# A change to a kernel

A Trainium2 kernel in raw Bass. Each change is traced through the code before it is run; then its result is given, and at the end why.

## The inputs

From the reference program:

~~~python
kernel_name = 'mk_conv_preact_d2_conv_nchw256_r2_3f93f1'
~~~

The reference program's inputs, by name, type and shape:

~~~text
x: float32 [2, 128, 32, 32]
L0_conv_Wq: float32 [8, 16, 16]
L0_conv_bq: float32 [8, 16]
L0_conv_Wk: float32 [8, 16, 16]
L0_conv_bk: float32 [8, 16]
L0_conv_Wv: float32 [8, 16, 16]
L0_conv_bv: float32 [8, 16]
L0_conv_Wp: float32 [8, 16, 16]
L0_conv_bp: float32 [8, 16]
L1_conv_conv_w: float32 [128, 1, 7, 7]
L1_conv_conv_b: float32 [128]
L1_conv_ln_g: float32 [128]
L1_conv_ln_b: float32 [128]
L1_conv_w1: float32 [128, 512]
L1_conv_b1: float32 [512]
L1_conv_w2: float32 [512, 128]
L1_conv_b2: float32 [128]
~~~

## The kernel

This version passes the check below. Parts that the changes do not touch are left out, as marked.

~~~python
from contextlib import ExitStack
import concourse.bass as bass
from concourse import mybir
F32 = mybir.dt.float32
BF16 = mybir.dt.bfloat16
ACT = mybir.ActivationFunctionType
ALU = mybir.AluOpType
AX = mybir.AxisListType
P = 128
B = 2
HEADS, D = 8, 16
SIDE = 32
N = SIDE * SIDE
T = B * HEADS
NT = N // P
HALF = N // 2
PARTS = 3
# ... lines 18 to 21 left out
SCALE = float(D) ** -0.5
VW = 32
PR = 4
KS = 7
PAD = KS // 2
WIDE = SIDE + 2 * PAD
PADDED = WIDE * WIDE
SHIFTS = 4
CG = P // SHIFTS
GROUPS = P // CG
SPAN = 2
# ... lines 33 to 41 stand in the diff
C_TAPS = C_MASK + CG
C_CONV = C_TAPS + TAPS
C_COLS = C_CONV + KS * KS
(V_BQ, V_BK, V_BP, V_CB, V_G, V_B, V_B2, V_B1) = range(C_COLS, C_COLS + 8)
C_END = V_B1 + FC
MIDDLE = T // 4 + 1
# ... lines 48 to 53 stand in the diff
        def sem(name):
            return ctx.enter_context(nc.semaphore(name))
        xs = sb("xs", [P, B, N])
        xn = sb("xn", [P, B, N])
        w = sb("w", [P, C_END])
# ... lines 59 to 62 left out
        ks = sb("ks", [P, T * N], BF16)
        va = sb("va", [P, T * NT * VW])
        pr = sb("pr", [P, PR, N])
# ... lines 66 to 73 left out
        ot = sb("ot", [P, NT, T * D])
        oc = sb("oc", [P, B, N])
        x1 = xs
        xpad = sb("xpad", [P, PADDED + SHIFTS])
        xr = sb("xr", [P, GROUPS, PADDED + SHIFTS])
# ... lines 79 to 86 stand in the diff
        warm = sb("warm", [P, HALF], BF16)
        b1s = sb("b1s", [P, FC])
        w1s = sb("w1s", [P, HID])
        w1g = sb("w1g", [P, HID])
        w2s = sb("w2s", [P, FC, P])
        ps = ctx.enter_context(nc.psum_tensor("ps", [P, 8, HALF], F32))
        sm = [ps[:, 2 * i:2 * i + 2, :].rearrange("p a n -> p (a n)") for i in range(2)]
        st = [ps[:, 4 + i, :] for i in range(2)]
        pv = ps[:, 6, :]
        mi = ps[:, 7, :]
# ... lines 97 to 99 left out
        acc = [spare[:, b * N:(b + 1) * N] for b in range(B)]
        acc_pool = spare[:, 2 * N:3 * N]
        product = spare[:, 3 * N:4 * N]
        y = [rest[:, b, :] for b in range(B)]
        whole = part[:, :, :, :].rearrange("p i n c -> p (i n c)").bitcast(F32)
        yc = [whole[:, b * N:(b + 1) * N] for b in range(B)]
# ... lines 106 to 117 stand in the diff
        ones = w[:, C_ONES:C_ONES + P]
        spreadm = ones
        def vec(c, n=1):
# ... lines 121 to 128 stand in the diff
            if full not in made:
                made[full] = sem(full)
            return made[full]
        s_ready = sem("s_ready")
        max_done = sem("max_done")
# ... lines 134 to 140 left out
        u_ready = sem("u_ready")
        ot_ready = sem("ot_ready")
        rd_ready = sem("rd_ready")
        ot_done = sem("ot_done")
        block = ctx.enter_context(nc.Block())
        def later(t, n):
# ... lines 147 to 154 stand in the diff
            nc.vector.bn_aggr(chan[:, :], stats[:, :]).then_inc(S("gn_chan"), 1)
            v.wait_ge(S("gn_mean"), n + 1)
            v.wait_ge(S("gn_chan"), n + 1)
            nc.vector.tensor_copy(mean[:, :], mi[:, 2 * n:2 * n + 1]).then_inc(S("gn_mean2"), 1)
            v.wait_ge(S("gn_mean2"), n + 1)
            nc.vector.tensor_tensor(dev[:, :], chan[:, 0:1], mean[:, :], ALU.subtract).then_inc(S("gn_dev"), 1)
            v.wait_ge(S("gn_dev"), n + 1)
            nc.vector.scalar_tensor_tensor(out=spread[:, :], in0=dev[:, :], scalar=dev[:, 0:1], in1=chan[:, 1:2],
                                           op0=ALU.mult, op1=ALU.add).then_inc(S("gn_spread"), 1)
# ... lines 164 to 173 stand in the diff
            nc.tensor.matmul(mi[:, 2 * n:2 * n + 1], group, chan[:, 0:1], start=True, stop=True).then_inc(S("gn_mean"), 1)
            t.wait_ge(S("gn_spread"), n + 1)
            nc.tensor.matmul(mi[:, 2 * n + 1:2 * n + 2], group, spread[:, :], start=True, stop=True)\
                .then_inc(S("gn_var"), 1)
        def gn_pool(g, n):
            ve, rs = gn_tiles[n][4:6]
            g.wait_ge(S("gn_ve"), n + 1)
            nc.gpsimd.tensor_tensor(rs[:, :], ve[:, :], power[:, 0:1], ALU.pow).then_inc(S("gn_rstd"), 1)
        @block.sync
        def _(sp):
# ... lines 184 to 189 left out
            def fetch_stack(b, lo, hi, done):
                for n in range(PARTS):
                    for i, (order, dst) in enumerate(((Q_ORDER, qs), (K_ORDER, ks))):
                        sp.wait_ge(S(f"sent{i}{n}", b), 16)
                        for g in range(STACK // D):
                            if order[g] == n:
                                sp.dma_start(
                                    dst[g * D:(g + 1) * D, (b * HEADS + lo) * N:(b * HEADS + hi) * N]
                                    .rearrange("d (h n) -> d h n", n=N),
                                    parts_dram[i, b, n, lo:hi].rearrange("h d n -> d h n")).then_inc(done, 16)
            sp.dma_start(xs[:, 0, :], x[0]).then_inc(S("x", 0), 16)
            sp.dma_start(w[:, :], wpack).then_inc(S("w"), 16)
            sp.dma_start(xs[:, 1, :], x[1]).then_inc(S("x", 1), 16)
            sp.dma_start(bv[:, :], bvrow).then_inc(S("bv"), 16)
            sp.dma_start(ks[STACK:ROWS, :], ones3).then_inc(S("kones"), 16)
            send_parts(0)
            fetch_stack(0, 0, 2, S("stack_first"))
            fetch_stack(0, 2, HEADS, S("stack", 0))
            sp.dma_start(w1s[:, :], w1).then_inc(S("w12"), 16)
            sp.dma_start(w2s[:, :, :], w2.rearrange("(f p) c -> p f c", p=P)).then_inc(S("w12"), 16)
            def row_max(s, r):
                sp.wait_ge(mt_done, s + 1)
                sp.dma_start(qs[STACK:ROWS, bass.ds(s * N, N)].rearrange("r (i p) -> r i p", p=P),
                             mrows[:, r, :]).then_inc(s_mrow[r], 16)
            row_max(0, 0)
            row_max(1, 1)
            send_parts(1)
            fetch_stack(1, 0, HEADS, S("stack", 1))
            with sp.Fori(1, T // 2) as pair:
# ... lines 219 to 235 stand in the diff
            nc.gpsimd.memset(zeros[:, :], 0.0).then_inc(S("power"), 1)
            nc.gpsimd.memset(warm[:, :], 0.0).then_inc(S("warm"), 1)
# ... lines 238 to 240 left out
            g.wait_ge(S("power"), 2)
            g.wait_ge(S("w"), 16)
            nc.gpsimd.tensor_copy(idb[:, :], ident).then_inc(S("idb"), 1)
            for b in range(B):
                gn_pool(g, b)
            nc.gpsimd.memset(xpad[:, :], 0.0).then_inc(S("xpad0"), 1)
# ... lines 247 to 250 left out
            def split_max(s, r):
                if later(s, 2):
                    g.wait_ge(mt_ready, s - 1)
                g.wait_ge(max_done, NT * s + NT)
                hi, mid, lo = (mparts[:, r, n * NT:(n + 1) * NT] for n in range(PARTS))
                nc.gpsimd.tensor_tensor(hi, zeros[:, :], mx[:, r, :], ALU.subtract).then_inc(m_step, 1)
                g.wait_ge(m_step, 5 * s + 1)
                nc.gpsimd.tensor_tensor(mres[:, r, :], mx[:, r, :], hi, ALU.add).then_inc(m_step, 1)
                g.wait_ge(m_step, 5 * s + 2)
                nc.gpsimd.tensor_tensor(mid, zeros[:, :], mres[:, r, :], ALU.subtract).then_inc(m_step, 1)
                g.wait_ge(m_step, 5 * s + 3)
                nc.gpsimd.tensor_tensor(mlast[:, r, :], mres[:, r, :], mid, ALU.add).then_inc(m_step, 1)
                g.wait_ge(m_step, 5 * s + 4)
# ... lines 264 to 302 stand in the diff
            nc.scalar.activation(loaded[:, :], zeros[:, 0:1], ACT.Exp).then_inc(S("loaded"), 1)
            a.wait_ge(S("w"), 16)
            a.wait_ge(S("va0"), 2)
            for b in range(B):
                for i in range(2):
# ... lines 308 to 310 left out
                    nc.scalar.activation(part[:, i, 0, :], sm[i], ACT.Identity, bias=vec(V_BQ + i)).then_inc(S(f"part{i}0", b), 1)
                a.wait_ge(S("projv", b), 1)
                for c in range(2):
                    for j in range(4):
                        last = nc.scalar.activation(
# ... lines 316 to 318 left out
                last.then_inc(S("va", b), 1)
            def copy_max(s, r):
# ... lines 321 to 323 left out
                nc.scalar.activation(mrows[:, r, :], mt, ACT.Copy).then_inc(mt_done, 1)
            def copy_u(t, r):
                a.wait_ge(pv_done, NT * t + NT)
# ... lines 327 to 334 stand in the diff
                            a.wait_ge(pv_done, NT * t + (j - PR + 1))
                        nc.scalar.activation(pr[:, j % PR, c * HALF:(c + 1) * HALF], st[c], ACT.Exp,
                                             scale=SCALE).then_inc(exp_done, 1)
                    if j == 0 and later(t, 1):
                        copy_u(t - 1, 1 - r)
                    if j == 3 and not last:
                        copy_max(t + 1, 1 - r)
            def finish(b):
                a.wait_ge(S("ot_T", b), 1)
                nc.scalar.activation(oc[:, b, :], sm[0], ACT.Copy).then_inc(S("oc", b), 1)
            copy_max(0, 0)
            head(0, 0)
            head(1, 1)
            with a.Fori(1, MIDDLE) as pair:
                head(2 * pair, 0)
                head(2 * pair + 1, 1)
# ... lines 351 to 371 stand in the diff
                for i in range(2):
                    v.wait_ge(S(f"proj{i}", b), 1)
                    v.wait_ge(S(f"part{i}0", b), 1)
                    nc.vector.scalar_tensor_tensor(out=rest[:, i, :], in0=sm[i], scalar=vec(V_BQ + i),
                                                   in1=part[:, i, 0, :], op0=ALU.add, op1=ALU.subtract)\
                        .then_inc(S(f"rest{i}", b), 1)
            def split_parts(b):
# ... lines 379 to 383 left out
                for i in range(2):
                    v.wait_ge(S(f"part{i}1", b), 1)
                    if b:
                        v.wait_ge(S(f"sent{i}2", b - 1), 16)
# ... lines 388 to 397 stand in the diff
                if i == 0 and later(s, 2):
                    v.wait_ge(m_step, 5 * s - 5)
                nc.vector.tensor_reduce(mx[:, r, i:i + 1], sm[i % 2], AX.X, ALU.max).then_inc(max_done, 1)
            def normalise(t, r):
                v.wait_ge(ot_ready, t + 1)
                nc.vector.reciprocal(rden[:, r, :, :], otp[:, :, :, D]).then_inc(rd_ready, 1)
                v.wait_ge(rd_ready, t + 1)
                nc.vector.tensor_tensor(
                    ot[:, :, bass.ds(t * D, D)].rearrange("p (q k) d -> p q k d", k=2),
                    otp[:, :, :, 0:D],
                    rden[:, r, :, :].rearrange("p q (k a) -> p q k a", a=1).broadcast_to([P, 4, 2, D]), ALU.mult).then_inc(ot_done, 1)
            def head(t, r, ahead=True):
                for i in range(NT):
                    if ahead:
                        maxima(t + 2, r, i)
                    if i == 5 and later(t, 1):
                        normalise(t - 1, 1 - r)
            def finish(b):
                v.wait_ge(S("projp", b), 1)
                nc.vector.scalar_tensor_tensor(out=x1[:, b, :], in0=sm[1], scalar=vec(V_BP), in1=xs[:, b, :],
# ... lines 418 to 452 stand in the diff
                maxima(1, 1, i)
            split_parts(1)
            head(0, 0)
            head(1, 1)
            with v.Fori(1, MIDDLE) as pair:
                head(2 * pair, 0)
                head(2 * pair + 1, 1)
            finish(0)
            for t in range(2 * MIDDLE, 2 * MIDDLE + 2):
                head(t, t % 2)
# ... lines 463 to 511 stand in the diff
                t_.wait_ge(S("xn", b), 1)
# ... lines 513 to 517 left out
                for i in range(2):
                    for c in range(2):
                        last = nc.tensor.matmul(sm[i][:, c * HALF:(c + 1) * HALF], vec(C_WQ + i * P, P),
                                                xn[:, b, c * HALF:(c + 1) * HALF], start=True, stop=True)
                    last.then_inc(S(f"proj{i}", b), 1)
                t_.wait_ge(S("bv"), 16)
                for j in range(NT):
                    o = st[j // 4][:, (j % 4) * P:(j % 4 + 1) * P]
                    nc.tensor.matmul(o, xn[:, b, j * P:(j + 1) * P], vec(C_WV, P), start=True, stop=False)
                    last = nc.tensor.matmul(o, ones[0:1, :], bv[:, :], start=False, stop=True)
# ... lines 528 to 539 left out
            def scores(s, i):
                if not (isinstance(s, int) and NT * s + i < 2):
                    t_.wait_ge(max_done, NT * s + (i - 1))
                for c in range(2):
                    last = nc.tensor.matmul(sm[i % 2][:, c * HALF:(c + 1) * HALF],
# ... lines 545 to 554 left out
            def turn_u(t, r):
                t_.wait_ge(u_ready, t + 1)
                t_.wait_ge(mt_done, T if isinstance(t, int) and t >= T - 2 else t + 3)
                if later(t, 1):
                    t_.wait_ge(ot_done, t)
                for i in range(2):
                    last = nc.tensor.transpose(mi[:, OT_AT + i * P:OT_AT + (i + 1) * P],
                                               u[:, r, i * P:(i + 1) * P], ident)
                last.then_inc(ot_ready, 1)
# ... lines 564 to 570 left out
            def times_v(t, r, j):
                if j == 0:
                    if later(t, 1):
                        t_.wait_ge(u_ready, t)
                t_.wait_ge(exp_done, 2 * NT * t + (2 * j + 2))
                for q in range(4):
                    last = nc.tensor.matmul(pv[q * VW:(q + 1) * VW, 0:2 * P], va[:, (t * NT + j) * VW:(t * NT + j + 1) * VW],
# ... lines 578 to 584 stand in the diff
                    scores_t(t, j)
                    if j:
                        times_v(t, r, j - 1)
                    if j == 2 and not last:
                        turn_max(t + 1, 1 - r)
                    if j == 5 and later(t, 1):
# ... lines 591 to 596 stand in the diff
                t_.wait_ge(max_done, NT * T if b else NT * (2 * MIDDLE + 2))
                for i in range(NT):
                    last = nc.tensor.transpose(
                        sm[0][:, i * P:(i + 1) * P],
                        ot[:, i, b * P:(b + 1) * P], ident)
                last.then_inc(S("ot_T", b), 1)
                t_.wait_ge(S("oc", b), 1)
                for c in range(2):
                    last = nc.tensor.matmul(sm[1][:, c * HALF:(c + 1) * HALF], vec(C_WP, P),
                                            oc[:, b, c * HALF:(c + 1) * HALF], start=True, stop=True)
                last.then_inc(S("projp", b), 1)
# ... lines 608 to 627 left out
            t_.wait_ge(S("x1", 0), 1)
            for t in range(2 * MIDDLE, 2 * MIDDLE + 2):
                head(t, t % 2)
            gn_pe(t_, B)
# ... lines 632 to 727 stand in the diff
    import concourse.bacc as bacc
# ... lines 729 to 738 left out
    centre = (eye - np.full((P, P), 1.0 / P, f32)).astype(f32)
# ... lines 740 to 769 left out
~~~

## The check

Each version is built for the chip and then run in the instruction-level simulator with its race detector on. The run must end, and the outputs must be finite and agree with the reference within bounds. A version can fail by a data race, a semaphore race, a deadlock, NaN or inf, wrong values, a read of memory that it has not written, or a refusal by the build. The simulator fills memory that was never written with NaN and refuses most reads of bytes that still belong to an earlier tile. The race detector takes semaphore waits and drains, with what follows from them, as order. Queue order serves between TensorE's matmuls and transposes, except in the row-tile case below; on another engine it does not order a compute instruction's write after an earlier compute instruction's read, whatever the distance. It also counts as data races, when nothing orders them, two engines on one PSUM bank and 32-partition quadrant, reads included; two matmuls from different row tiles of one tiling mode into one bank and quadrant; and two Pool instructions in which different Q7 cores both read or both write the same 16 partitions, the cores being counted from each operand's start partition. A wait on an engine's compute instruction covers its earlier compute instructions. Most reads of SBUF or PSUM bytes last written under another tensor's name are refused, padding included.

## Change 1, to the kernel above

~~~diff
--- before.py
+++ after.py
@@ -33,9 +33,11 @@
 TAPS = GROUPS * KS * SPAN
 HID = 4 * P
 FC = HID // P
-PE_ROWS = (4, 3)
-DVE_ROWS = (2, 3)
-POOL_ROWS = (1, 1)
+PE_ROWS = (4, 4)
+DVE_TAPS = (13, 14)
+POOL_TAPS = tuple(KS * KS - KS * PE_ROWS[b] - DVE_TAPS[b] for b in range(B))
+PIECES = ((0, 0, N), (1, 0, HALF), (1, HALF, N))
+TOP = SIDE // 2 + PAD
 GN_EPS = 1e-5
 LN_EPS = 1e-6
 (C_WQ, C_WK, C_WV, C_WP, C_ID, C_CENTRE, C_GROUP, C_MEAN, C_ONES, C_MASK) = range(0, 10 * P, P)
@@ -48,6 +50,7 @@
 OT_AT = 128
 def build(nc, x, wpack, bvrow, ones3, w1, w2, out):
     parts_dram = nc.dram_tensor("parts_dram", (2, B, PARTS, HEADS, D, N), BF16, kind="Internal").ap()
+    pad_dram = nc.dram_tensor("pad_dram", (B, P, PADDED + SHIFTS), F32, kind="Internal").ap()
     with ExitStack() as ctx:
         def sb(name, shape, dt=F32):
             return ctx.enter_context(nc.sbuf_tensor(name, shape, dt))
@@ -79,8 +82,8 @@
         wt = sb("wt", [P, TAPS, CG])
         gn_tiles = [[sb(f"gn{k}_{n}", [P, m]) for n, m in (("stats", 12), ("chan", 2), ("dev", 1), ("spread", 1), ("vareps", 1), ("rstd", 1), ("mean", 1))]
                     for k in range(2 * B)]
-        vareps = sb("vareps", [P, B, NT])
-        rstd = sb("rstd", [P, B, NT])
+        vareps = sb("vareps", [P, len(PIECES), NT])
+        rstd = sb("rstd", [P, len(PIECES), NT])
         zeros = sb("zeros", [P, NT])
         power = sb("power", [P, NT])
         loaded = sb("loaded", [P, 1])
@@ -106,12 +109,18 @@
         sq = y
         yn = xn
         diag = whole[:, B * N:(B + 1) * N]
-        hid = pr
+        hid = [ks[:, 0:HEADS * N].bitcast(F32).rearrange("p (f n) -> p f n", f=FC), pr]
         fin = [oc[:, b, :] for b in range(B)]
         lower = ps[:, 4:6, :].rearrange("p a n -> p (a n)")
-        conv_out = [sm[0], lower]
-        scale_out = [sm[0], lower]
+        conv_out = sm[0]
+        centred = sm[1]
         mlp_out = lower
+        def var_out(k):
+            return sm[0][:, 0:NT] if k == 0 else pv[:, NT * k:NT * k + tiles(k)]
+        def scale_out(k):
+            return sm[1] if k == 0 else mi
+        def tiles(k):
+            return (PIECES[k][2] - PIECES[k][1]) // P
         ident = w[:, C_ID:C_ID + P]
         centre = w[:, C_CENTRE:C_CENTRE + P]
         group = w[:, C_GROUP:C_GROUP + P]
@@ -121,8 +130,13 @@
             return w[:, c:c + n]
         def image(tile):
             return tile.rearrange("p (a c) -> p a c", c=SIDE)
-        def window(dy, dx):
-            return xpad[:, 0:PADDED].rearrange("p (a c) -> p a c", c=WIDE)[:, dy:dy + SIDE, dx:dx + SIDE]
+        def window(k, tap):
+            _, lo, hi = PIECES[k]
+            dy, dx = tap // KS, tap % KS
+            return xpad[:, 0:PADDED].rearrange("p (a c) -> p a c", c=WIDE)[
+                :, lo // SIDE + dy:hi // SIDE + dy, dx:dx + SIDE]
+        def weight(tap):
+            return w[:, C_CONV + tap:C_CONV + tap + 1]
         made = {}
         def S(name, b=None):
             full = name if b is None else f"{name}_{b}"
@@ -147,8 +161,8 @@
             return not isinstance(t, int) or t >= n
         def gn_dve(v, n, source, arrived, dest, done):
             stats, chan, dev, spread, ve, rs, mean = gn_tiles[n]
-            v.wait_ge(*arrived)
             for c in range(2):
+                v.wait_ge(*arrived(c))
                 nc.vector.bn_stats(stats[:, 6 * c:6 * c + 6],
                                    source[:, c * HALF:(c + 1) * HALF]).then_inc(S("gn_stats"), 1)
             v.wait_ge(S("gn_stats"), 2 * n + 2)
@@ -164,10 +178,14 @@
             v.wait_ge(S("gn_var"), n + 1)
             nc.vector.tensor_scalar(ve[:, :], mi[:, 2 * n + 1:2 * n + 2], GN_EPS, None, ALU.add).then_inc(S("gn_ve"), 1)
             v.wait_ge(S("gn_rstd"), n + 1)
-            if len(dest.shape) == 3:
-                source = source.rearrange("p (a c) -> p a c", c=SIDE)
-            nc.vector.tensor_scalar(dest, source, mean[:, 0:1], rs[:, 0:1],
-                                    ALU.subtract, ALU.mult).then_inc(done, 1)
+            if len(dest.shape) == 2:
+                nc.vector.tensor_scalar(dest, source, mean[:, 0:1], rs[:, 0:1],
+                                        ALU.subtract, ALU.mult).then_inc(done, 1)
+            else:
+                for c in range(2):
+                    rows = slice(c * SIDE // 2, (c + 1) * SIDE // 2)
+                    nc.vector.tensor_scalar(dest[:, rows, :], image(source)[:, rows, :], mean[:, 0:1], rs[:, 0:1],
+                                            ALU.subtract, ALU.mult).then_inc(done, 1)
         def gn_pe(t, n):
             _, chan, _, spread, _, _, _ = gn_tiles[n]
             t.wait_ge(S("gn_chan"), n + 1)
@@ -219,17 +237,26 @@
                 row_max(2 * pair, 0)
                 row_max(2 * pair + 1, 1)
             for b in range(B):
-                sp.wait_ge(S("xpad", b), 1)
-                if b:
-                    sp.wait_ge(S("conv", b - 1), 1)
-                for g in range(GROUPS):
+                ends = (0, TOP * WIDE, (SIDE + PE_ROWS[b] - 1) * WIDE)
+                for h in range(2):
+                    lo, hi = ends[h], ends[h + 1]
+                    sp.wait_ge(S("xpad", b), h + 1)
+                    sp.dma_start(pad_dram[b, :, lo + h * SHIFTS:hi + SHIFTS],
+                                 xpad[:, lo + h * SHIFTS:hi + SHIFTS]).then_inc(S(f"pad_sent{h}", b), 16)
+                for h in range(2):
+                    lo, hi = ends[h], ends[h + 1]
+                    sp.wait_ge(S(f"pad_sent{h}", b), 16)
+                    if b:
+                        sp.wait_ge(S("conv0", b - 1), 1)
+                        sp.wait_ge(S("conv1", b - 1), 1)
                     for s in range(SHIFTS):
-                        sp.dma_start(xr[s * CG:(s + 1) * CG, g, 0:PADDED],
-                                     xpad[g * CG:(g + 1) * CG, s:s + PADDED]).then_inc(S("rep", b), 16)
-            for b in range(B):
-                sp.wait_ge(S("fin", b), 1)
-                sp.dma_start(out[b], fin[b]).then_inc(S("out"), 16)
-            sp.wait_ge(S("out"), 16 * B)
+                        sp.dma_start(xr[s * CG:(s + 1) * CG, :, lo:hi],
+                                     pad_dram[b, :, lo + s:hi + s].rearrange("(g c) n -> c g n", c=CG))\
+                            .then_inc(S(f"rep{h}", b), 16)
+            for k, (b, lo, hi) in enumerate(PIECES):
+                sp.wait_ge(S("fin", k), 1)
+                sp.dma_start(out[b][:, lo:hi], fin[b][:, lo:hi]).then_inc(S("out"), 16)
+            sp.wait_ge(S("out"), 16 * len(PIECES))
         @block.gpsimd
         def _(g):
             nc.gpsimd.memset(power[:, :], -0.5).then_inc(S("power"), 1)
@@ -264,39 +291,47 @@
                 nc.gpsimd.tensor_tensor(lo, zeros[:, :], mlast[:, r, :], ALU.subtract).then_inc(m_step, 1)
             split_max(0, 0)
             split_max(1, 1)
-            made_taps = []
-            def conv_taps(b, n):
-                first = KS - POOL_ROWS[b]
-                for k in range(len(made_taps), min(len(made_taps) + n, POOL_ROWS[b] * KS)):
-                    dy, dx = first + k // KS, k % KS
-                    weight = w[:, C_CONV + dy * KS + dx:C_CONV + dy * KS + dx + 1]
+            def conv_taps(lo, hi):
+                for k in range(lo, min(hi, POOL_TAPS[0])):
+                    tap = KS * PE_ROWS[0] + DVE_TAPS[0] + k
                     if k == 0:
-                        g.wait_ge(S("xpad", b), 1)
-                        if b:
-                            g.wait_ge(S("acc", b - 1), 1)
-                        nc.gpsimd.tensor_scalar(image(acc_pool), window(dy, dx), weight, 0.0, ALU.mult, ALU.add)\
-                            .then_inc(S("pool_tap", b), 1)
+                        g.wait_ge(S("xpad", 0), 2)
+                        nc.gpsimd.tensor_scalar(image(acc_pool), window(0, tap), weight(tap), 0.0, ALU.mult, ALU.add)\
+                            .then_inc(S("pool_tap", 0), 1)
                     else:
-                        g.wait_ge(S("pool_tap", b), k)
-                        nc.gpsimd.tensor_scalar(image(product), window(dy, dx), weight, 0.0, ALU.mult, ALU.add)\
-                            .then_inc(S("pool_product", b), 1)
-                        g.wait_ge(S("pool_product", b), k)
-                        nc.gpsimd.tensor_tensor(acc_pool, acc_pool, product, ALU.add).then_inc(S("pool_tap", b), 1)
-                    made_taps.append(k)
+                        g.wait_ge(S("pool_tap", 0), k)
+                        nc.gpsimd.tensor_scalar(image(product), window(0, tap), weight(tap), 0.0, ALU.mult, ALU.add)\
+                            .then_inc(S("pool_product"), 1)
+                        g.wait_ge(S("pool_product"), k)
+                        nc.gpsimd.tensor_tensor(acc_pool, acc_pool, product, ALU.add).then_inc(S("pool_tap", 0), 1)
+            def add_products(h, lo, hi):
+                for k in range(max(lo, 1), min(hi, POOL_TAPS[1])):
+                    m = (POOL_TAPS[1] - 1) * h + k - 1
+                    g.wait_ge(S("act_product"), POOL_TAPS[1] * h + k + 1)
+                    if m:
+                        g.wait_ge(S("pool_tap", 1), m)
+                    half = acc_pool[:, h * HALF:(h + 1) * HALF]
+                    nc.gpsimd.tensor_tensor(half, half, product[:, m % 2 * HALF:(m % 2 + 1) * HALF], ALU.add)\
+                        .then_inc(S("pool_tap", 1), 1)
+            def ln_pow(k):
+                g.wait_ge(S("ln_ve", k), 1)
+                nc.gpsimd.tensor_tensor(rstd[:, k, 0:tiles(k)], vareps[:, k, 0:tiles(k)], power[:, 0:tiles(k)],
+                                        ALU.pow).then_inc(S("ln_rstd", k), 1)
             with g.Fori(1, MIDDLE + 2) as pair:
                 split_max(2 * pair, 0)
                 split_max(2 * pair + 1, 1)
             gn_pool(g, B)
             for s in (T - 2, T - 1):
                 split_max(s, s % 2)
-                conv_taps(0, 2)
-            conv_taps(0, KS * KS)
+                conv_taps(2 * (s - T + 2), 2 * (s - T + 3))
+            conv_taps(4, POOL_TAPS[0])
+            ln_pow(0)
             gn_pool(g, B + 1)
-            made_taps.clear()
-            conv_taps(1, KS * KS)
-            for b in range(B):
-                g.wait_ge(S("ln_ve", b), 1)
-                nc.gpsimd.tensor_tensor(rstd[:, b, :], vareps[:, b, :], power[:, :], ALU.pow).then_inc(S("ln_rstd", b), 1)
+            add_products(0, 0, POOL_TAPS[1])
+            add_products(1, 0, 4)
+            ln_pow(1)
+            add_products(1, 4, POOL_TAPS[1])
+            ln_pow(2)
         @block.scalar
         def _(a):
             a.wait_ge(S("power"), 2)
@@ -327,8 +362,10 @@
                 if later(t, 2):
                     a.wait_ge(ot_ready, t - 1)
                 nc.scalar.activation(u[:, r, :], pv[:, 0:2 * P], ACT.Copy).then_inc(u_ready, 1)
-            def head(t, r, last=False):
+            def head(t, r, last=False, middle=None):
                 for j in range(NT):
+                    if j == 4 and middle:
+                        middle()
                     for c in range(2):
                         a.wait_ge(st_ready, 2 * NT * t + (2 * j + c + 1))
                         if c == 0 and not (isinstance(t, int) and NT * t + j < PR):
@@ -351,21 +388,45 @@
             finish(0)
             for t in range(2 * MIDDLE, T - 2):
                 head(t, t % 2)
+            def ln_square(k):
+                b, lo, hi = PIECES[k]
+                a.wait_ge(S("centred", k), 1)
+                nc.scalar.activation(sq[b][:, lo:hi], centred[:, lo:hi], ACT.Square).then_inc(S("sq", k), 1)
+                nc.scalar.activation(yc[b][:, lo:hi], centred[:, lo:hi], ACT.Copy).then_inc(S("yc", k), 1)
+            def gelus(k):
+                b, lo, hi = PIECES[k]
+                for f in range(FC):
+                    a.wait_ge(S("hid"), FC * k + f + 1)
+                    a.wait_ge(S("b1"), 1)
+                    nc.scalar.activation(hid[b][:, f, lo:hi], sm[f % 2][:, lo:hi], ACT.Gelu,
+                                         bias=b1s[:, f:f + 1]).then_inc(S("gelu"), 1)
+            def products(h, lo, hi):
+                for k in range(lo, min(hi, POOL_TAPS[1])):
+                    tap = KS * PE_ROWS[1] + DVE_TAPS[1] + k
+                    a.wait_ge(S("xpad", 1), 2)
+                    a.wait_ge(S("acc", 0), 1)
+                    if k == 0:
+                        dest = acc_pool[:, h * HALF:(h + 1) * HALF]
+                    else:
+                        m = (POOL_TAPS[1] - 1) * h + k - 1
+                        if m >= 2:
+                            a.wait_ge(S("pool_tap", 1), m - 1)
+                        dest = product[:, m % 2 * HALF:(m % 2 + 1) * HALF]
+                    nc.scalar.activation(image(dest), window(1 + h, tap), ACT.Copy, scale=weight(tap))\
+                        .then_inc(S("act_product"), 1)
             head(T - 2, 0)
-            head(T - 1, 1, last=True)
+            head(T - 1, 1, last=True, middle=lambda: ln_square(0))
             copy_u(T - 1, 1)
-            finish(1)
-            for b in range(B):
-                a.wait_ge(S("centred", b), 1)
-                nc.scalar.activation(sq[b], sm[1], ACT.Square).then_inc(S("sq", b), 1)
-                nc.scalar.activation(yc[b], sm[1], ACT.Copy).then_inc(S("yc", b), 1)
-            for b in range(B):
-                for f in range(FC):
-                    a.wait_ge(S("hid"), FC * b + f + 1)
-                    if b:
-                        a.wait_ge(S("mlp", 0), 1)
-                    a.wait_ge(S("b1"), 1)
-                    nc.scalar.activation(hid[:, f, :], sm[f % 2], ACT.Gelu, bias=b1s[:, f:f + 1]).then_inc(S("gelu"), 1)
+            a.wait_ge(S("ot_T", 1), 1)
+            nc.scalar.activation(oc[:, 1, 0:HALF], lower[:, 0:HALF], ACT.Copy).then_inc(S("oc", 1), 1)
+            gelus(0)
+            products(0, 0, POOL_TAPS[1])
+            products(1, 0, 4)
+            ln_square(1)
+            products(1, 4, POOL_TAPS[1])
+            gelus(1)
+            ln_square(2)
+            gelus(2)
         @block.vector
         def _(v):
             def split_rest(b):
@@ -388,10 +449,10 @@
                     nc.vector.tensor_tensor(part[:, i, 2, :], rest[:, i, :], part[:, i, 1, :], ALU.subtract)\
                         .then_inc(S(f"part{i}2", b), 1)
             v.wait_ge(S("w"), 16)
-            gn_dve(v, 0, xs[:, 0, :], (S("x", 0), 16), xn[:, 0, :], S("xn", 0))
+            gn_dve(v, 0, xs[:, 0, :], lambda c: (S("x", 0), 16), xn[:, 0, :], S("xn", 0))
             split_rest(0)
             split_parts(0)
-            gn_dve(v, 1, xs[:, 1, :], (S("x", 1), 16), xn[:, 1, :], S("xn", 1))
+            gn_dve(v, 1, xs[:, 1, :], lambda c: (S("x", 1), 16), xn[:, 1, :], S("xn", 1))
             split_rest(1)
             def maxima(s, r, i):
                 v.wait_ge(s_ready, NT * s + (i + 1))
@@ -418,35 +479,63 @@
                                                op0=ALU.add, op1=ALU.add).then_inc(S("x1", b), 1)
             def norm_mid(b):
                 if b:
-                    v.wait_ge(S("rep", b - 1), 16 * GROUPS * SHIFTS)
-                    v.wait_ge(S("pool_tap", b - 1), POOL_ROWS[b - 1] * KS)
+                    for h in range(2):
+                        v.wait_ge(S(f"pad_sent{h}", b - 1), 16)
+                    v.wait_ge(S("pool_tap", b - 1), POOL_TAPS[b - 1])
                 v.wait_ge(S("xpad0"), 1)
                 inner = xpad[:, 0:PADDED].rearrange("p (a c) -> p a c", c=WIDE)[:, PAD:PAD + SIDE, PAD:PAD + SIDE]
-                gn_dve(v, B + b, x1[:, b, :], (S("x1", b), 1), inner, S("xpad", b))
-            made_taps = []
-            def conv_taps(b, n):
-                for k in range(len(made_taps), min(len(made_taps) + n, DVE_ROWS[b] * KS)):
-                    dy, dx = PE_ROWS[b] + k // KS, k % KS
-                    weight = w[:, C_CONV + dy * KS + dx:C_CONV + dy * KS + dx + 1]
-                    if k == 0:
-                        v.wait_ge(S("xpad", b), 1)
+                gn_dve(v, B + b, x1[:, b, :], lambda c: (S("x1", b), c + 1 if b else 1), inner, S("xpad", b))
+            def conv_taps(k, lo, hi=None):
+                b, first, end = PIECES[k]
+                before = DVE_TAPS[b] * (k - b)
+                sums = image(acc[b][:, first:end])
+                for n in range(lo, DVE_TAPS[b] if hi is None else min(hi, DVE_TAPS[b])):
+                    tap = KS * PE_ROWS[b] + n
+                    if n == 0:
+                        v.wait_ge(S("xpad", b), 2)
                         if b == 0:
                             v.wait_ge(st_ready, 2 * NT * (HEADS + 1))
-                        nc.vector.tensor_scalar(image(acc[b]), window(dy, dx), weight, vec(V_CB), ALU.mult, ALU.add)\
+                        nc.vector.tensor_scalar(sums, window(k, tap), weight(tap), vec(V_CB), ALU.mult, ALU.add)\
                             .then_inc(S("dve_tap", b), 1)
                     else:
-                        v.wait_ge(S("dve_tap", b), k)
-                        nc.vector.scalar_tensor_tensor(out=image(acc[b]), in0=window(dy, dx), scalar=weight,
-                                                       in1=image(acc[b]), op0=ALU.mult, op1=ALU.add)\
-                            .then_inc(S("dve_tap", b), 1)
-                    made_taps.append(k)
-            def conv_sum(b):
-                v.wait_ge(S("dve_tap", b), DVE_ROWS[b] * KS)
-                v.wait_ge(S("pool_tap", b), POOL_ROWS[b] * KS)
-                nc.vector.tensor_tensor(acc[b], acc[b], acc_pool, ALU.add).then_inc(S("acc", b), 1)
-                v.wait_ge(S("acc", b), 1)
-                v.wait_ge(S("conv", b), 1)
-                nc.vector.tensor_tensor(y[b], conv_out[b], acc[b], ALU.add).then_inc(S("y", b), 1)
+                        v.wait_ge(S("dve_tap", b), before + n)
+                        nc.vector.scalar_tensor_tensor(out=sums, in0=window(k, tap), scalar=weight(tap), in1=sums,
+                                                       op0=ALU.mult, op1=ALU.add).then_inc(S("dve_tap", b), 1)
+            def conv_sum(k):
+                b, lo, hi = PIECES[k]
+                v.wait_ge(S("dve_tap", b), DVE_TAPS[b] * (k - b + 1))
+                v.wait_ge(S("pool_tap", b), (POOL_TAPS[b] - b) * (k - b + 1))
+                nc.vector.tensor_tensor(acc[b][:, lo:hi], acc[b][:, lo:hi], acc_pool[:, lo:hi], ALU.add)\
+                    .then_inc(S("acc", k), 1)
+                v.wait_ge(S("acc", k), 1)
+                v.wait_ge(S(f"conv{lo // HALF}", b), 1)
+                v.wait_ge(S(f"conv{hi // HALF - 1}", b), 1)
+                nc.vector.tensor_tensor(y[b][:, lo:hi], conv_out[:, lo:hi], acc[b][:, lo:hi], ALU.add)\
+                    .then_inc(S("y", k), 1)
+            def ln_root(k):
+                v.wait_ge(S("ln_var", k), 1)
+                nc.vector.tensor_scalar(vareps[:, k, 0:tiles(k)], var_out(k), LN_EPS, None, ALU.add)\
+                    .then_inc(S("ln_ve", k), 1)
+            def ln_diag(k):
+                v.wait_ge(S("ln_rstd", k), 1)
+                if k:
+                    v.wait_ge(S("scale", k - 1), 1)
+                nc.vector.tensor_tensor(
+                    diag[:, 0:tiles(k) * P].rearrange("p (i c) -> p i c", c=P),
+                    ident.rearrange("p (a c) -> p a c", a=1).broadcast_to([P, tiles(k), P]),
+                    rstd[:, k, 0:tiles(k)].rearrange("p (i a) -> p i a", a=1).broadcast_to([P, tiles(k), P]), ALU.mult)\
+                    .then_inc(S("diag", k), 1)
+            def ln_apply(k):
+                b, lo, hi = PIECES[k]
+                v.wait_ge(S("scale", k), 1)
+                v.wait_ge(S("yc", k), 1)
+                nc.vector.tensor_tensor(yn[:, b, lo:hi], yc[b][:, lo:hi], scale_out(k)[:, 0:hi - lo], ALU.mult)\
+                    .then_inc(S("yn", k), 1)
+            def output(k):
+                b, lo, hi = PIECES[k]
+                v.wait_ge(S("mlp", k), 1)
+                nc.vector.scalar_tensor_tensor(out=fin[b][:, lo:hi], in0=mlp_out[:, lo:hi], scalar=vec(V_B2),
+                                               in1=x1[:, b, lo:hi], op0=ALU.add, op1=ALU.add).then_inc(S("fin", k), 1)
             for i in range(NT):
                 maxima(0, 0, i)
             for i in range(NT):
@@ -463,49 +552,44 @@
             norm_mid(0)
             for t in range(2 * MIDDLE + 2, T - 2):
                 head(t, t % 2)
-            conv_taps(0, KS)
-            head(T - 2, 0, ahead=False)
-            conv_taps(0, KS)
-            head(T - 1, 1, ahead=False)
-            conv_taps(0, KS * KS)
-            normalise(T - 1, 1)
             v.wait_ge(S("w12"), 32)
             nc.vector.tensor_scalar(w1g[:, :], w1s[:, :], vec(V_G), None, ALU.mult).then_inc(S("w1g"), 1)
+            conv_taps(0, 0, 3)
             v.wait_ge(S("lnb"), 1)
-            nc.vector.tensor_tensor(b1s[:, :], pv[:, 0:FC], vec(V_B1, FC), ALU.add).then_inc(S("b1"), 1)
-            def ln_root(b):
-                v.wait_ge(S("ln_var", b), 1)
-                nc.vector.tensor_scalar(vareps[:, b, :], pv[:, 32 + NT * b:32 + NT * b + NT], LN_EPS, None, ALU.add)\
-                    .then_inc(S("ln_ve", b), 1)
-                v.wait_ge(S("ln_ve", b), 1)
-                v.wait_ge(S("ln_rstd", b), 1)
-                if b:
-                    v.wait_ge(S("scale", b - 1), 1)
-                nc.vector.tensor_tensor(
-                    diag.rearrange("p (i c) -> p i c", c=P),
-                    ident.rearrange("p (a c) -> p a c", a=1).broadcast_to([P, NT, P]),
-                    rstd[:, b, :].rearrange("p (i a) -> p i a", a=1).broadcast_to([P, NT, P]), ALU.mult)\
-                    .then_inc(S("diag", b), 1)
-            def ln_apply(b):
-                v.wait_ge(S("scale", b), 1)
-                v.wait_ge(S("yc", b), 1)
-                nc.vector.tensor_tensor(yn[:, b, :], yc[b], scale_out[b], ALU.mult).then_inc(S("yn", b), 1)
-            made_taps.clear()
-            finish(1)
+            nc.vector.tensor_tensor(b1s[:, :], sm[1][:, 0:FC], vec(V_B1, FC), ALU.add).then_inc(S("b1"), 1)
+            conv_taps(0, 3, 8)
+            normalise(T - 3, 1)
+            conv_taps(0, 8)
+            conv_sum(0)
+            ln_root(0)
+            ln_diag(0)
+            normalise(T - 2, 0)
+            ln_apply(0)
+            normalise(T - 1, 1)
+            v.wait_ge(S("ot_T", 1), 2)
+            nc.vector.tensor_copy(oc[:, 1, HALF:N], lower[:, HALF:N]).then_inc(S("oc_low"), 1)
+            for c in range(2):
+                v.wait_ge(S("projp", 1), c + 1)
+                cols = slice(c * HALF, (c + 1) * HALF)
+                nc.vector.scalar_tensor_tensor(out=x1[:, 1, cols], in0=lower[:, cols], scalar=vec(V_BP),
+                                               in1=xs[:, 1, cols], op0=ALU.add, op1=ALU.add).then_inc(S("x1", 1), 1)
             norm_mid(1)
-            conv_sum(0)
-            conv_taps(1, 7)
-            ln_root(0)
-            conv_taps(1, 4)
-            ln_apply(0)
-            conv_taps(1, KS * KS)
+            conv_taps(1, 0)
+            output(0)
             conv_sum(1)
+            conv_taps(2, 0, 5)
             ln_root(1)
+            conv_taps(2, 5, 6)
+            ln_diag(1)
+            conv_taps(2, 6, 8)
             ln_apply(1)
-            for b in range(B):
-                v.wait_ge(S("mlp", b), 1)
-                nc.vector.scalar_tensor_tensor(out=fin[b], in0=mlp_out, scalar=vec(V_B2), in1=x1[:, b, :],
-                                               op0=ALU.add, op1=ALU.add).then_inc(S("fin", b), 1)
+            conv_taps(2, 8)
+            conv_sum(2)
+            ln_root(2)
+            ln_diag(2)
+            ln_apply(2)
+            output(1)
+            output(2)
         @block.tensor
         def _(t_):
             def project(b):
@@ -578,7 +662,7 @@
                                             pr[:, j % PR, 2 * P * q:2 * P * (q + 1)],
                                             start=(j == 0), stop=(j == NT - 1))
                 last.then_inc(pv_done, 1)
-            def head(t, r, ahead=True, last=False):
+            def head(t, r, ahead=True, last=False, also=()):
                 for j in range(NT):
                     if j == 0:
                         t_.wait_ge(s_mrow[r], (t - r) * 8 + 16)
@@ -591,6 +675,9 @@
                         turn_u(t - 1, 1 - r)
                     if ahead:
                         scores(t + 2, j)
+                    for step, function, *given in also:
+                        if step == j:
+                            function(*given)
                 times_v(t, r, NT - 1)
             def finish(b):
                 t_.wait_ge(ot_done, HEADS * (b + 1))
@@ -632,96 +719,128 @@
             t_.wait_ge(S("gn_ve"), B + 1)
             for t in range(2 * MIDDLE + 2, T - 2):
                 head(t, t % 2)
-            head(T - 2, 0, ahead=False)
-            head(T - 1, 1, ahead=False, last=True)
-            turn_u(T - 1, 1)
-            def conv(b, half):
-                for m in range(PE_ROWS[b] * SPAN):
+            def conv(b, half, lo, hi):
+                if lo == 0:
+                    t_.wait_ge(S(f"rep{half}", b), 16 * SHIFTS)
+                for m in range(lo, hi):
                     dy, e = m // SPAN, m % SPAN
                     at = (dy + half * SIDE // 2) * WIDE + e * SHIFTS
                     for g in range(GROUPS):
                         rows = xr[:, g, at:at + SIDE // 2 * WIDE].rearrange("p (a c) -> p a c", c=WIDE)
-                        last = nc.tensor.matmul(conv_out[b][g * CG:(g + 1) * CG, half * HALF:(half + 1) * HALF],
+                        last = nc.tensor.matmul(conv_out[g * CG:(g + 1) * CG, half * HALF:(half + 1) * HALF],
                                                 wt[:, g * KS * SPAN + m, :], rows[:, :, 0:SIDE],
                                                 start=(m == 0), stop=(m == PE_ROWS[b] * SPAN - 1))
-                if half:
-                    last.then_inc(S("conv", b), 1)
-            def centre_out(b):
-                t_.wait_ge(S("y", b), 1)
-                if b:
-                    t_.wait_ge(S("yc", b - 1), 1)
-                for c in range(2):
-                    last = nc.tensor.matmul(sm[1][:, c * HALF:(c + 1) * HALF], centre, y[b][:, c * HALF:(c + 1) * HALF],
-                                            start=True, stop=True)
-                last.then_inc(S("centred", b), 1)
-            def ln_var(b):
-                t_.wait_ge(S("sq", b), 1)
-                t_.wait_ge(S("ln_ve", b - 1) if b else S("b1"), 1)
-                for i in range(NT):
-                    last = nc.tensor.matmul(pv[:, 32 + NT * b + i:32 + NT * b + i + 1], sq[b][:, i * P:(i + 1) * P],
+                if hi == PE_ROWS[b] * SPAN:
+                    last.then_inc(S(f"conv{half}", b), 1)
+            def first_bias():
+                t_.wait_ge(S("w12"), 32)
+                t_.wait_ge(S("wt"), 1)
+                t_.wait_ge(max_done, NT * T)
+                for f in range(FC):
+                    last = nc.tensor.matmul(sm[1][:, f:f + 1], w1s[:, f * P:(f + 1) * P], vec(V_B), start=True, stop=True)
+                last.then_inc(S("lnb"), 1)
+            def banks(k):
+                _, lo, hi = PIECES[k]
+                return [slice(c, c + HALF) for c in range(lo, hi, HALF)]
+            def centre_out(k):
+                b = PIECES[k][0]
+                t_.wait_ge(S("y", k), 1)
+                t_.wait_ge(S("b1"), 1)
+                for cols in banks(k):
+                    last = nc.tensor.matmul(centred[:, cols], centre, y[b][:, cols], start=True, stop=True)
+                last.then_inc(S("centred", k), 1)
+            def ln_var(k):
+                b, lo, _ = PIECES[k]
+                t_.wait_ge(S("sq", k), 1)
+                if k == 2:
+                    t_.wait_ge(S("ln_ve", 1), 1)
+                for i in range(tiles(k)):
+                    last = nc.tensor.matmul(var_out(k)[:, i:i + 1], sq[b][:, lo + i * P:lo + (i + 1) * P],
                                             vec(C_MEAN), start=True, stop=True)
-                last.then_inc(S("ln_var", b), 1)
-            def ln_scale(b):
-                t_.wait_ge(S("diag", b), 1)
-                for c in range(2):
-                    last = nc.tensor.matmul(scale_out[b][:, c * HALF:(c + 1) * HALF], spreadm,
+                last.then_inc(S("ln_var", k), 1)
+            def ln_scale(k):
+                t_.wait_ge(S("diag", k), 1)
+                t_.wait_ge(S("yn", 1) if k == 2 else S("yc", k), 1)
+                for c in range(len(banks(k))):
+                    last = nc.tensor.matmul(scale_out(k)[:, c * HALF:(c + 1) * HALF], ones,
                                             diag[:, c * HALF:(c + 1) * HALF], start=True, stop=True)
-                last.then_inc(S("scale", b), 1)
-            def mlp(b, f):
+                last.then_inc(S("scale", k), 1)
+            def mlp(k, f, c=None):
+                b = PIECES[k][0]
                 if f == 0:
-                    t_.wait_ge(S("yn", b), 1)
+                    t_.wait_ge(S("yn", k), 1)
                     t_.wait_ge(S("w1g"), 1)
-                if b or f >= 2:
-                    t_.wait_ge(S("gelu"), FC * b + f - 1)
-                elif f == 1:
-                    t_.wait_ge(S("yc", 1), 1)
-                for c in range(2):
-                    last = nc.tensor.matmul(sm[f % 2][:, c * HALF:(c + 1) * HALF], w1g[:, f * P:(f + 1) * P],
-                                            yn[:, b, c * HALF:(c + 1) * HALF], start=True, stop=True)
-                last.then_inc(S("hid"), 1)
-            def mlp_down(b, f):
-                t_.wait_ge(S("gelu"), FC * b + f + 1)
+                elif f >= 2:
+                    t_.wait_ge(S("gelu"), FC * k + f - 1)
+                for n, cols in enumerate(banks(k)):
+                    if c is None or c == n:
+                        last = nc.tensor.matmul(sm[f % 2][:, cols], w1g[:, f * P:(f + 1) * P],
+                                                yn[:, b, cols], start=True, stop=True)
+                if c != 0:
+                    last.then_inc(S("hid"), 1)
+            def mlp_down(k, f):
+                b = PIECES[k][0]
+                t_.wait_ge(S("gelu"), FC * k + f + 1)
                 if f == 0:
-                    t_.wait_ge(S("fin", 0) if b else S("yn", 1), 1)
-                for c in range(2):
-                    last = nc.tensor.matmul(mlp_out[:, c * HALF:(c + 1) * HALF], w2s[:, f, :],
-                                            hid[:, f, c * HALF:(c + 1) * HALF], start=(f == 0), stop=(f == FC - 1),
-                                            skip_group_check=True)
+                    if k:
+                        t_.wait_ge(S("fin", 0), 1)
+                    else:
+                        t_.wait_ge(S("x1", 1), 2)
+                for cols in banks(k):
+                    last = nc.tensor.matmul(mlp_out[:, cols], w2s[:, f, :], hid[b][:, f, cols],
+                                            start=(f == 0), stop=(f == FC - 1), skip_group_check=True)
                 if f == FC - 1:
-                    last.then_inc(S("mlp", b), 1)
-            t_.wait_ge(S("w12"), 32)
-            t_.wait_ge(u_ready, T)
-            for f in range(FC):
-                last = nc.tensor.matmul(pv[:, f:f + 1], w1s[:, f * P:(f + 1) * P], vec(V_B), start=True, stop=True)
-            last.then_inc(S("lnb"), 1)
-            finish(1)
-            t_.wait_ge(S("wt"), 1)
-            t_.wait_ge(S("rep", 0), 16 * GROUPS * SHIFTS)
-            conv(0, 0)
+                    last.then_inc(S("mlp", k), 1)
+            units = PE_ROWS[0] * SPAN
+            head(T - 2, 0, ahead=False,
+                 also=[(0, first_bias)] + [(n * 7 // units + 1, conv, 0, 0, n, n + 1) for n in range(units)])
+            head(T - 1, 1, ahead=False, last=True,
+                 also=[(n * 2 // units, conv, 0, 1, n, n + 1) for n in range(units)]
+                 + [(3, centre_out, 0), (5, ln_var, 0), (7, ln_scale, 0)])
+            mlp(0, 0, 0)
+            turn_u(T - 1, 1)
+            mlp(0, 0, 1)
+            t_.wait_ge(ot_done, T)
+            for i in range(NT):
+                last = nc.tensor.transpose(lower[:, i * P:(i + 1) * P], ot[:, i, P:2 * P], ident)
+                if i % (NT // 2) == NT // 2 - 1:
+                    last.then_inc(S("ot_T", 1), 1)
+            mlp(0, 1, 0)
+            for c, done in enumerate((S("oc", 1), S("oc_low"))):
+                t_.wait_ge(done, 1)
+                nc.tensor.matmul(lower[:, c * HALF:(c + 1) * HALF], vec(C_WP, P), oc[:, 1, c * HALF:(c + 1) * HALF],
+                                 start=True, stop=True).then_inc(S("projp", 1), 1)
+            mlp(0, 1, 1)
+            mlp(0, 2)
             gn_pe(t_, B + 1)
-            conv(0, 1)
-            centre_out(0)
-            ln_var(0)
-            t_.wait_ge(S("rep", 1), 16 * GROUPS * SHIFTS)
-            conv(1, 0)
-            ln_scale(0)
-            conv(1, 1)
-            centre_out(1)
-            mlp(0, 0)
-            ln_var(1)
-            mlp(0, 1)
-            mlp(0, 2)
-            ln_scale(1)
             mlp(0, 3)
             for f in range(FC):
                 mlp_down(0, f)
+            units = PE_ROWS[1] * SPAN
+            conv(1, 0, 0, units)
+            conv(1, 1, 0, units // 2)
+            centre_out(1)
+            conv(1, 1, units // 2, units - 1)
+            ln_var(1)
+            conv(1, 1, units - 1, units)
+            ln_scale(1)
             mlp(1, 0)
             mlp(1, 1)
+            centre_out(2)
+            mlp(1, 2)
+            ln_var(2)
+            mlp(1, 3)
+            mlp_down(1, 0)
+            ln_scale(2)
+            for f in range(1, FC):
+                mlp_down(1, f)
+            mlp(2, 0)
+            mlp(2, 1)
             for f in range(2, FC):
-                mlp(1, f)
-                mlp_down(1, f - 2)
+                mlp(2, f)
+                mlp_down(2, f - 2)
             for f in range(2, FC):
-                mlp_down(1, f)
+                mlp_down(2, f)
     return nc
 def kernel(**inputs):
     import numpy as np
~~~

### Trace

1. The hunks, in the diff's order.
 - Constants: PE rows (4,4), `DVE_TAPS` (13,14), `POOL_TAPS` (8,7), `PIECES` of 1024, 512 and 512 columns, `TOP` = 16+3 = 19.
 - `pad_dram` is a new DRAM tensor [2, 128, 1448].
 - `vareps`/`rstd` gain a third slot.
 - `hid[0]` aliases `ks`; `conv_out` is `sm[0]`, `centred` is `sm[1]`; `var_out` and `scale_out` use `pv`/`mi` for later pieces.
 - `window` and `weight` go per piece and tap.
 - `gn_dve`: an arrival wait per half, and for the padded destination two writes, each incrementing `done`.
 - SP: `xpad` goes to `pad_dram` in two sends, then to `xr` in two groups of four loads (`pad_sent{h}`, `rep{h}`); the output goes out in pieces.
 - Pool: taps for batch 0, `add_products` for batch 1, `ln_pow`.
 - ACT: `ln_square`, `gelus`, `products`, and `middle` in `head`.
 - DVE: taps, sums and layer norm per piece; new tail order.
 - PE: conv units inside the last two heads, a tail by piece.

2. Tap counts. 49 - 28 - 13 = 8 and 49 - 28 - 14 = 7. `conv_sum(0)` waits for `pool_tap_0` at 8, and Pool gives one per k = 0..7. For k = 1 the wait is (7-1)*1 = 6, for k = 2 it is 12; `add_products` makes six increments per half. `dve_tap_1` reaches 14 after piece 1 and 28 after piece 2, as the waits ask. All agree.

3. The ACT product ring. Per half, six products use slots m%2, with m = 0..11. ACT at m waits `pool_tap_1 >= m-1`, the completion of add m-2 that last read that slot. Pool at m waits `act_product >= 7h+k+1`: for h = 0, k = 1 this is 2, for h = 1, k = 6 it is 14. ACT issues these in the same order. The slots are ordered.

4. PE reach into `xr`. Half 0, dy = 3, e = 1: at = 118, and the last element read is 118+570+31 = 719, below 722. Half 1, dy = 3, e = 1: at = 726, last element 1327, below 1330. Each half waits for its own `rep` at 64, four loads of 16, and half 1 follows half 0 on PE. The bounds hold.

5. Deadlock through the interleaved heads? `centre_out` at j = 3 of head T-1 needs `y_0`. DVE reaches that after `normalise(T-3, 1)`, which `turn_u(T-3)` in head T-2 at j = 5 feeds. `conv1_0` is incremented by j = 1 of head T-1, since 7*2//8 = 1. ACT enters `ln_square(0)` before its exp of j = 4, and PE needs only the exp of j = 3 to get to `times_v` of step 4. `ln_scale` at j = 7 needs `diag_0`, which DVE issues before `normalise(T-2, 0)`. No cycle shows in the printed lines.

6. Banks in the tail. `first_bias` writes `sm[1]` after `max_done` reaches NT*T. `mlp(0,0,0)` writes `sm[0]` after `yn_0`, which follows `y_0` and `ln_ve_0`. PE puts `ot` into `lower` after `ot_done` T, hence after `copy_u(T-1)` and every exp. ACT reads bank 4 after `ot_T_1` at 1 while PE transposes into bank 5; DVE copies bank 5 after 2. These are different banks.

7. The two writes of `xpad`. `inner` is rows 3..34, columns 3..34 of the 38-wide image. `rows = slice(c * SIDE // 2, (c + 1) * SIDE // 2)` gives c = 0 padded rows 3..18 and c = 1 padded rows 19..34. The first element c = 1 writes is 19*38 + 3 = 725. `xpad_b` is 1 after the first write and 2 after the second.

8. Does the first send stay within what the first write finished? For b = 0, `ends` = (0, 722, 35*38 = 1330). With h = 0 SP runs `sp.wait_ge(S("xpad", b), h + 1)`, a wait for 1, then sends `xpad[:, 0:hi+SHIFTS]` = [0, 726). Elements 722, 723 and 724 are columns 0..2 of row 19, zero padding. Element 725 is column 3 of row 19, an image element that belongs to the c = 1 write.

9. Is there another order between that DMA and the c = 1 write? DVE issues the second `tensor_scalar` directly after the first, with no wait between them. SP has no wait for `xpad` at 2 before the h = 0 send; that comes only before h = 1. DVE does not wait for `pad_sent0_0` before its second write: the `pad_sent` waits in `norm_mid` cover only the previous batch. So the DMA reads `xpad[:, 725]` while DVE may write it, on all 128 partitions. The Trainium skill, in its DMA page, gives the completion semaphore as the ordering an author has, and no such wait stands here. Batch 1 has the same pair.

10. Does the second send refresh it? It starts at lo + SHIFTS = 722 + 4 = 726, so column 725 of `pad_dram` comes only from the first send. The h = 1 load with s = 3 reads [725, 1333), and places 725 at `xr` 722, which PE reads for half 1, dy = 3, the centre column. The byte therefore matters: a stale one would give wrong sums. In time, the second DVE write may still land before the DMA reads, so the values may well come out right; the missing order remains either way.

11. Other `xpad` neighbours. Pool, DVE and ACT taps wait for `xpad` at 2. `norm_mid(1)` waits for both sends and for `pool_tap_0` at 8, and its own batch-0 taps precede `acc_0`, which DVE waits for. Those close.

12. `hid[0]` overlay: `ks[:, 0:8192]` in BF16 is 4096 floats, 4 by 1024, and covers the heads of batch 0. PE's scores on it finished before `hid` increments, and the gelus write it before `mlp_down(0)` reads it. It is written before it is read.

13. Weighing. No deadlock, bad count or illegal operand shows in the printed lines. The certain fault is the DMA read of [0, 726) against the DVE write at 725, unordered on every schedule and met at the first `norm_mid(0)`. Wrong values from the same byte are only possible. The forecast is a data race on `xpad`.

Verdict before the run: it fails with a data race (chance of passing: 4 in 100).

### Result

The version deadlocked.

~~~text
DeadlockException: Deadlock detected!
simulate(): machine quiescent with 50 timeline(s) still parked — deadlock:
  core 0 I-1506: parked on SemWait { wait: SyncWait { sync_type: semaphore, id: 111, ant_name: Some("ot_ready"), wait_mode: sem_ge_imm, wait_value: Some(14), wait_reg: None }, receive_overhead_ns: 7 }
  core 0 I-3331: parked on SemWait { wait: SyncWait { sync_type: semaphore, id: 150, ant_name: Some("rep0_0"), wait_mode: sem_ge_imm, wait_value: Some(64), wait_reg: None }, receive_overhead_ns: 29 }
[cut]
~~~

## Trying a fix

The cut message shows `rep0_0 >= 64`, the wait of `conv(0, 0, ...)`, and `ot_ready >= 14`, an output wait behind it. Unit 0 runs at j = 1 of PE head 14; `turn_max(15)` follows at j = 2. SP sends `xpad` only after its loop's `row_max(15, 1)`, which needs `mt_done` 16, hence that `turn_max`. Hoisting conv set this off. SP must serve batch 0 between `row_max(14)` and `row_max(15)`; this keeps the conv placement. The tail has the same slip: PE's `ln_var(2)` waits for `sq_2`, ACT's `gelus(1)` before it waits for `hid` 8, and PE raises that in `mlp(1, 3)`, after `ln_var(2)`. Those two swap. Steps 8 and 9 hold for element 725: cut both send boundaries at SHIFTS - 1, since the first loads read only below 725.

~~~diff
--- before.py
+++ after.py
@@ -234,14 +234,17 @@
             send_parts(1)
             fetch_stack(1, 0, HEADS, S("stack", 1))
-            with sp.Fori(1, T // 2) as pair:
+            with sp.Fori(1, T // 2 - 1) as pair:
                 row_max(2 * pair, 0)
                 row_max(2 * pair + 1, 1)
+            row_max(T - 2, 0)
             for b in range(B):
+                if b:
+                    row_max(T - 1, 1)
                 ends = (0, TOP * WIDE, (SIDE + PE_ROWS[b] - 1) * WIDE)
                 for h in range(2):
                     lo, hi = ends[h], ends[h + 1]
                     sp.wait_ge(S("xpad", b), h + 1)
-                    sp.dma_start(pad_dram[b, :, lo + h * SHIFTS:hi + SHIFTS],
-                                 xpad[:, lo + h * SHIFTS:hi + SHIFTS]).then_inc(S(f"pad_sent{h}", b), 16)
+                    sp.dma_start(pad_dram[b, :, lo + h * (SHIFTS - 1):hi + SHIFTS - 1],
+                                 xpad[:, lo + h * (SHIFTS - 1):hi + SHIFTS - 1]).then_inc(S(f"pad_sent{h}", b), 16)
                 for h in range(2):
                     lo, hi = ends[h], ends[h + 1]
@@ -829,6 +832,6 @@
             centre_out(2)
             mlp(1, 2)
+            mlp(1, 3)
             ln_var(2)
-            mlp(1, 3)
             mlp_down(1, 0)
             ln_scale(2)
~~~

SP's batch 0 work now needs `xpad_0` and `row_max(14)`, both fed before head 14, and `row_max(15)` still precedes its use in head 15. `gelus(1)` gets its eighth `hid` before `ln_var(2)` waits. The sends cover [0, 725) and [725, 1333), just what the loads read. The Fori now covers s = 2..13 and the literals 14 and 15. A race through a left-out alias, or in the rearranged tail's banks, remains the main risk. Chance of passing: 77 in 100.

The patched version passed the check.

The pass confirms that the run now ends without a race; the patched version was not run on a chip. It cures both cycles and keeps the early conv units. `row_max(15)` now queues behind batch 0's sends, and `ln_var(2)` behind `mlp(1, 3)`. "SP must serve batch 0 between" those two calls is too strict: starting head 14's units at j = 3 would also mend the first. The body of `turn_max` and the opening wait of `copy_max` are left out, so the step from `turn_max(15)` to `mt_done` 16 rests on their names and call sites. No run tested the swap or the shorter send alone. "Steps 8 and 9 hold" is false of step 9 for batch 0, in the failing version and in the patched order alike, since SP's earlier `row_max` waits order the pair.

## Why change 1 failed

The rule comes from the code: queues run in order, and a cycle of waits across them can never be met. Before the change `conv(0, 0)` stood after both last heads, and ACT squared both batches before any gelu, so neither cycle existed. A chip would hang too. The Trainium skill's page on debugging hangs lists unsatisfiable semaphore waits as a cause.

The trace in hindsight. The forecast was wrong. Step 5 asked the deadlock question but followed only PE, DVE and ACT, and assumed that the first conv unit's `rep0_0` would arrive. Step 4 quoted that wait's 64 and checked the reach and the count of loads, not when SP issues them. "No cycle shows" in step 5 and "No deadlock" in step 13 are therefore false. Step 5 also left `gelus(1)` against `ln_var(2)` unvisited.

The numbers of steps 7, 8 and 10 recount correctly. Step 9's claim that no other order stands between the pair is false for batch 0 in the failing version. SP reaches that send only after `row_max(15)`, whose `mt_done` 16 comes from PE's `turn_max(15)`. In head 13 PE has by then waited in `scores(15, i)` for `max_done` up to 126, counts that DVE's `maxima` raise after `norm_mid(0)` and both its writes. Step 13's "unordered on every schedule and met at the first `norm_mid(0)`" is therefore false. So, for batch 0, are step 10's "the missing order remains either way" and step 13's claim that wrong values from that byte are possible.

For batch 1 no such wait stands, so the race is real there, but SP never reached that send. Moving batch 0's sends ahead of `row_max(T - 1, 1)` takes away the order that came through `row_max(15)`, but `row_max(14)` still gives one. Its `mt_done` 15 follows PE's `turn_max(14)` in head 13, and in head 12 PE has waited in `scores(14, i)` for `max_done` up to 118, a count that DVE raises after `norm_mid(0)`. The shorter send is therefore needed for batch 1 only; for batch 0 it is harmless. In the patched version `hi + SHIFTS - 1` ends the first send at 725, exclusive, and the second starts at 725.

To carry over. When work that waits on a DMA is moved earlier into a compute queue, find where the DMA's issuing queue stands at that moment. Check that none of its earlier waits needs something which the moved work now precedes. The second cycle has no DMA in it: the same check serves for any wait on another queue, as with `ln_var(2)` ahead of `mlp(1, 3)`.
